# A change to a kernel

A Trainium2 kernel in raw Bass. Each change is traced through the code before it is run; then its result is given, and at the end why.

## The inputs

From the reference program:

~~~python
kernel_name = 'mk_conv_seq_d4_conv_nhwc96_r2_2deded'
~~~

The reference program's inputs, by name, type and shape:

~~~text
x: float32 [8, 64, 64, 48]
L0_conv_w_qkv: float32 [48, 144]
L0_conv_b_qkv: float32 [144]
L0_conv_w_ln: float32 [48, 48]
L0_conv_b_ln: float32 [48]
L0_conv_bn_gamma: float32 [48]
L0_conv_bn_beta: float32 [48]
L0_conv_bn_mean: float32 [48]
L0_conv_bn_var: float32 [48]
L0_conv_w1: float32 [1, 1, 96, 96]
L0_conv_b1: float32 [96]
L0_conv_w2: float32 [3, 3, 96, 96]
L0_conv_b2: float32 [96]
L0_conv_w3: float32 [1, 1, 96, 48]
L0_conv_b3: float32 [48]
L1_conv_dw_kernel: float32 [3, 3, 1, 48]
L1_conv_dw_bias: float32 [48]
L1_conv_pw_kernel: float32 [1, 1, 48, 48]
L1_conv_pw_bias: float32 [48]
L1_conv_gamma: float32 [48]
L1_conv_beta: float32 [48]
L1_conv_moving_mean: float32 [48]
L1_conv_moving_var: float32 [48]
L2_conv_Wr: float32 [48, 4]
L2_conv_br: float32 [4]
L2_conv_Wpw: float32 [4, 48, 192]
L2_conv_bpw: float32 [4, 192]
L2_conv_Wdw: float32 [4, 3, 3, 192]
L2_conv_bdw: float32 [4, 192]
L2_conv_Wpwl: float32 [4, 192, 48]
L2_conv_bpwl: float32 [4, 48]
L2_conv_g1: float32 [192]
L2_conv_b1: float32 [192]
L2_conv_m1: float32 [192]
L2_conv_v1: float32 [192]
L2_conv_g2: float32 [192]
L2_conv_b2: float32 [192]
L2_conv_m2: float32 [192]
L2_conv_v2: float32 [192]
L2_conv_g3: float32 [48]
L2_conv_b3: float32 [48]
L2_conv_m3: float32 [48]
L2_conv_v3: float32 [48]
L3_conv_dw_kernel: float32 [3, 3, 1, 48]
L3_conv_dw_bias: float32 [48]
L3_conv_pw_kernel: float32 [1, 1, 48, 48]
L3_conv_pw_bias: float32 [48]
L3_conv_gamma: float32 [48]
L3_conv_beta: float32 [48]
L3_conv_moving_mean: float32 [48]
L3_conv_moving_var: float32 [48]
~~~

## The kernel

This version passes the check below. Parts that the changes do not touch are left out, as marked.

~~~python
from contextlib import ExitStack
import concourse.bass as bass
from concourse import mybir
F32 = mybir.dt.float32
F32R = mybir.dt.float32r
ALU = mybir.AluOpType
ACT = mybir.ActivationFunctionType
AX = mybir.AxisListType
IMAGES, H, W, C = 8, 64, 64, 48
C2 = 2 * C
TOKENS = H * W
PAIRS = H // 2
HALF = TOKENS // 2
STEP = 2
RUN = PAIRS // STEP
EXPERTS = 4
M = 192
M1 = 128
M2 = M - M1
TAPS = 9
WP = W + 2
BANK = 512
CHUNKS = TOKENS // BANK
PCHUNKS = HALF // BANK
ROWS = BANK // W
Q_AT, X_AT, ONE_AT, K_AT, TOK = 0, C, 2 * C, 2 * C + 1, 3 * C + 1
ODD_AT = 64
# ... lines 28 to 31 left out
L0, L1, L3, L2 = 0, 1, 2, 3
# ... lines 33 to 40 left out
Y_DW, Y_DWB, Y_B1, Y_B3 = 0, 2 * TAPS, 2 * TAPS + 2, 2 * TAPS + 4
# ... lines 42 to 51 left out
class Ring:
# ... lines 53 to 55 left out
    def bank(self, k):
        return self.banks[k % 2]
    def take(self, pe, image, k):
        sem, each, nth = self.readers[k - 2]
        if k >= 2:
            pe.wait_ge(sem, image * each + nth)
        elif not self.first_free and (not isinstance(image, int) or image > 0):
            pe.wait_ge(sem, image * each)
        return self.banks[k % 2]
class Chain:
    def __init__(self, sem, each):
        self.sem, self.each = sem, each
    def begin(self, engine, image):
        self.engine, self.image, self.k = engine, image, 0
    def __call__(self, instruction):
        instruction.then_inc(self.sem, 1)
        self.k += 1
        self.engine.wait_ge(self.sem, self.image * self.each + self.k)
# ... lines 74 to 80 left out
def conv_chain_kernel(nc, a, out):
    ctx = ExitStack()
    with ctx:
# ... lines 84 to 146 left out
        h1b = sb("h1b", [128, PAIRS + 2, WP])
        dwa = sb("dwa", [128, H, W])
        dwb = sb("dwb", [128, PAIRS, W])
# ... lines 150 to 173 left out
        banks = [ctx.enter_context(nc.psum_tensor(f"bank{n}", [128, BANK], F32)) for n in range(8)]
# ... lines 175 to 182 left out
        rw_done, expand_done, project_done, l3_done, outt_done = (sem(n) for n in ("rw_done", "expand_done", "project_done", "l3_done", "outt_done"))
# ... lines 184 to 191 left out
        b_copied = {n: [sem(f"b{n}_copied{m}") for m in range(PCHUNKS)] for n in (L1, L3)}
# ... lines 193 to 197 left out
        h1b_ready, h1a_ready, h2_ready = (sem(n) for n in ("h1b_ready", "h1a_ready", "h2_ready"))
        v3_ready, ah3_ready, al3_ready = (sem(n) for n in ("v3_ready", "ah3_ready", "al3_ready"))
        sync_waits = sem("sync_waits")
        outc_ready, ot_ready, stored = sem("outc_ready"), sem("ot_ready"), sem("stored")
        attn_chain, attn2_chain = Chain(sem("attn_chain"), 7), Chain(sem("attn2_chain"), 2)
        weight_chain = Chain(sem("weight_chain"), 11)
        rk_ready, mean_sum, pc_ready = sem("rk_ready"), sem("mean_sum"), sem("pc_ready")
        project_weight_chain = Chain(sem("project_weight_chain"), 4)
        tap_step, x2_read = sem("tap_step"), sem("x2_read")
# ... lines 207 to 211 left out
        B_W3, B_L1, B_RW, B_HALO, B_E = 0, (4, 5, 6, 7), 8, 9, 10
        ring_b = Ring(banks[2:4], [(v_ready, PCHUNKS, n + 1) for n in range(PCHUNKS)]
# ... lines 214 to 236 left out
        BY_CONV1, BY_CONV2, BY_PROJECT = 0, CHUNKS, 2 * CHUNKS
# ... lines 238 to 255 left out
        LAST_STEPS = in_turn(0, 1) + in_turn(3) + in_turn(4) + in_turn(5)
        def last_value(n, t):
            return TAP_STEPS * LAST + LAST_STEPS.index((n, t)) + 1
        LAST = IMAGES - 1
# ... lines 260 to 266 left out
        def dyn_of(image):
            return dyn_last if image is LAST else dyn[:, :]
# ... lines 269 to 306 left out
        for par in range(2):
            half, apart = slice(par * C, (par + 1) * C), slice(par * ODD_AT, par * ODD_AT + C)
# ... lines 309 to 322 left out
        for r0, rows, src in ((U_BPW, EXPERTS, a["L2_conv_bpw"]), (U_BDW, EXPERTS, a["L2_conv_bdw"]),
                              (U_WDW, EXPERTS * TAPS, a["L2_conv_Wdw"].rearrange("e h w m -> (e h w) m"))):
# ... lines 325 to 339 left out
        H1B_WRITES, H1A_WRITES = 6, 8
# ... lines 341 to 344 left out
        def _(dve):
            for n, tile in enumerate(cleared_tiles):
                nc.vector.memset(tile[:], 0.0).then_inc(cleared, 1)
            steps = [0]
            def step(instruction, name=None):
                instruction.then_inc(prep_dve, 1)
                steps[0] += 1
                dve.wait_ge(prep_dve, steps[0])
                if name is not None:
                    marks[name] = steps[0]
# ... lines 355 to 390 left out
            for par in range(2):
                step(nc.vector.tensor_scalar(qkw[:, par * C2:(par + 1) * C2], wqk[:, :], mask_token[:, par:par + 1], None, ALU.mult))
# ... lines 393 to 401 left out
            def prepare_conv2():
# ... lines 403 to 407 left out
                step(nc.vector.tensor_copy(w2_row[:, :, :], w2_row_f.rearrange("p (t o) -> p t o", t=3)))
                for tile, rows in ((y1_parts, H + 2), (a_parts[L1], PAIRS + 2), (a_parts[L3], PAIRS + 2)):
                    edge = tile[:, :, :, :].bitcast(F32)
                    step(nc.vector.memset(edge[:, :, 0:rows:rows - 1, :], 0.0))
# ... lines 412 to 417 stand in the diff
                marks["conv2"] = steps[0]
            def prepare_norms():
                dve.wait_ge(prep_pe, 10)
                step(nc.vector.tensor_copy(col96[:, :], banks[7][0:P2, 0:T_ROWS]))
# ... lines 422 to 424 left out
            def prepare_pairs():
# ... lines 426 to 428 left out
                step(nc.vector.tensor_scalar(norm1[:, 0:M1], ident[:, :], invm[:, 0, 0:1], None, ALU.mult))
                step(nc.vector.tensor_scalar(norm1[0:M2, M1:M], ident[0:M2, 0:M2], invm[0:M2, 1, 0:1], None, ALU.mult))
                step(nc.vector.tensor_scalar(norm3[:, :], ident[0:C, 0:C], inv96[0:C, L2:L2 + 1], None, ALU.mult))
                dve.wait_ge(prep_pe, 12)
                for n, (layer, s0, pwb) in enumerate(((L1, T_S1, T_PWB1), (L3, T_S3, T_PWB3))):
# ... lines 434 to 446 left out
                marks["pairs"] = steps[0]
            def prepare_experts():
# ... lines 449 to 459 left out
                for half in range(2):
                    step(nc.vector.memset(mask_half[half * M2:(half + 1) * M2, half:half + 1], 1.0))
                for c in range(2):
# ... lines 463 to 466 left out
                    step(nc.vector.tensor_scalar(lin[:, Y_B1 + c, :], colm[:, c, U_BPW:U_BPW + EXPERTS], invm[:, c, 0:1], None, ALU.mult))
                    step(nc.vector.tensor_copy(lin_const[:, Y_DWB + c:Y_DWB + c + 1], shiftm[:, c, 1:2]))
                    step(nc.vector.tensor_copy(lin_const[:, Y_B1 + c:Y_B1 + c + 1], shiftm[:, c, 0:1]))
# ... lines 470 to 520 left out
            def depthwise_at(image, place, steps=slice(None)):
                if image is not None:
                    done = sum(steps_at[:place])
                    chosen = range(done, done + steps_at[place])[steps]
                    depthwise(image, chosen.start, chosen.stop)
            def depthwise(image, s0, s1):
                for s in range(s0, s1):
# ... lines 528 to 530 left out
                    if s == 0:
                        after(dve, stored, 16 * STORES * image)
                        dve.wait_ge(h1b_ready, H1B_WRITES * (image + 1))
# ... lines 534 to 543 left out
            def depthwise_last(chosen):
                for n, t in LAST_STEPS[chosen]:
                    taps, dst, c = last_unit(n)
                    weight = dyn_last[:, Y_DW + c * TAPS + t:Y_DW + c * TAPS + t + 1]
                    if t == 1 and n >= OTHER_UNITS:
                        dve.wait_ge(tap1_ready, (UNITS - 2) * LAST + n - 2)
                    if t == 0:
                        nc.vector.tensor_scalar(dst, taps[0], weight, dyn_last[:, Y_DWB + c:Y_DWB + c + 1],
                                                ALU.mult, ALU.add).then_inc(tap_step, 1)
                    else:
                        if (n, t - 1) in LAST_STEPS:
                            dve.wait_ge(tap_step, last_value(n, t - 1))
                        nc.vector.scalar_tensor_tensor(out=dst, in0=taps[t], scalar=weight,
                                                       in1=dst, op0=ALU.mult, op1=ALU.add).then_inc(tap_step, 1)
            def halo_out(f):
                bank = ring_b.bank(B_HALO)
                dve.wait_ge(expand_done, 13 * f + 1)
                for n, (half, r) in enumerate(((slice(0, M2), PAIRS + 1), (slice(M2, M1), 0))):
                    nc.vector.tensor_scalar(h1b[half, r, 1:W + 1], bank[half, n * W:(n + 1) * W],
                                            dyn_of(f)[half, Y_B1 + 1:Y_B1 + 2], 0.0, ALU.add, ALU.max).then_inc(h1b_ready, 1)
            def h1b_rows(f, n):
                par, g = n % 2, n // 2
                r0 = 1 + 2 * ROWS * g + par
                dve.wait_ge(expand_done, 13 * f + n + 2)
                nc.vector.tensor_scalar(h1b[:, r0:r0 + 2 * ROWS - 1:2, 1:W + 1],
                                        ring_b.bank(B_E + n)[:, :].rearrange("p (j w) -> p j w", w=W),
                                        dyn_of(f)[:, Y_B1 + 1:Y_B1 + 2], 0.0, ALU.add, ALU.max).then_inc(h1b_ready, 1)
            def conv1_out(image, f):
# ... lines 572 to 575 left out
                for k in range(CHUNKS + 1):
# ... lines 577 to 584 left out
                    nc.vector.tensor_tensor(y1_view(y1_h, k - 1), bank.rearrange("p (j w) -> p j w", w=W), y1_tokens(k - 1), ALU.max).then_inc(y1h_ready, 1)
# ... lines 586 to 622 left out
            def l3_low_part(b, m):
                dve.wait_ge(v3_ready, PCHUNKS * b + m + 1)
                dve.wait_ge(ah3_ready, PCHUNKS * b + m + 1)
                low_part(a_h[L3], a_l[L3], v, m).then_inc(al3_ready, 1)
# ... lines 627 to 637 left out
            def route(f):
                dve.wait_ge(rw_done, f + 1)
                nc.vector.scalar_tensor_tensor(out=rwz[:, :], in0=ring_b.bank(B_RW)[:, 0:EXPERTS], scalar=1.0 / TOKENS, in1=br[:, :],
# ... lines 641 to 646 left out
            def mix_weights(f):
                weight_chain.begin(dve, f)
                dve.wait_ge(rw_ready, f + 1)
                weight_chain(nc.vector.tensor_tensor(prod[:, :, :], lin[:, :, :], columns(rw[:, :], 0, [[0, Y_ALL], [1, EXPERTS]]), ALU.mult))
                weight_chain(nc.vector.tensor_reduce(dyn_of(f), prod[:, :, :], axis=AX.X, op=ALU.add))
                weight_chain(nc.vector.tensor_tensor(dyn_of(f), dyn_of(f), lin_const[:, :], ALU.add))
                mix(weight_chain, wk[:, :], wpw[:, :, :])
                parts = ((slice(0, M1), slice(0, M1)), (slice(E_OTHER, E_OTHER + M2), slice(M1, M)))
                for dst, src in parts:
                    weight_chain(nc.vector.tensor_copy(ew_h[:, dst], wk[:, src]))
                for dst, src in parts:
                    weight_chain(nc.vector.tensor_tensor(ew_l[:, dst], wk[:, src], ew_h[:, dst].bitcast(F32), ALU.subtract))
                weight_chain.end()
            def mix_project(f):
                project_weight_chain.begin(dve, f)
                mix(project_weight_chain, pk[:, :, :].rearrange("p c f -> p (c f)"),
                    wpl[:, :, :, :].rearrange("p e c f -> p e (c f)"))
                project_weight_chain.end()
            def project_weights():
                nc.vector.tensor_copy(pc[:, 0, :], pk[:, 0, :]).then_inc(pc_ready, 1)
                for half in range(2):
                    nc.vector.tensor_scalar(pc[:, 1 + half, :], pk[:, 1, :], mask_half[:, half:half + 1], None, ALU.mult)\
                        .then_inc(pc_ready, 1)
            def iteration(f, attn, back):
# ... lines 671 to 673 left out
                depthwise_at(back, BY_PROJECT)
                w3_out(f, PCHUNKS - 1)
                depthwise_at(back, BY_PROJECT + 1)
                l1_low_part(f, PCHUNKS - 1)
                depthwise_at(back, BY_PROJECT + 2)
                x2_low_part(f, 0)
                if back is not None:
                    l3_low_part(back, 0)
                depthwise_at(back, BY_PROJECT + 3)
                x2_low_part(f, 1)
                if back is not None:
                    depthwise_at(back, BY_PROJECT + 4)
                    l3_low_part(back, 1)
                    depthwise_at(back, BY_PROJECT + 5)
# ... lines 688 to 690 left out
                if back is not None:
                    l3_low_part(back, 2)
# ... lines 693 to 695 left out
                if back is not None:
                    l3_low_part(back, 3)
                x2_low_part(f, 3)
                if back is None:
# ... lines 700 to 707 stand in the diff
                else:
                    route(f)
                    mix_weights(f)
                    mix_project(f)
# ... lines 712 to 716 left out
                halo_out(f)
                norm_of_k(attn)
                h1b_rows(f, 0)
                conv1_weights(attn)
                h1b_rows(f, 1)
                conv1_out(attn, f)
            def last_iteration(f, back):
                conv2_out(f, back)
                depthwise_at(back, BY_PROJECT)
                w3_out(f, PCHUNKS - 1)
                depthwise_at(back, BY_PROJECT + 1)
                l1_low_part(f, PCHUNKS - 1)
                depthwise_at(back, BY_PROJECT + 2)
                x2_low_part(f, 0)
                l3_low_part(back, 0)
                depthwise_at(back, BY_PROJECT + 3)
                x2_low_part(f, 1)
                l3_low_part(back, 1)
                depthwise_at(back, BY_PROJECT + 4, steps=slice(0, 3))
                x2_low_part(f, 2)
                depthwise_at(back, BY_PROJECT + 4, steps=slice(3, None))
                depthwise_at(back, BY_PROJECT + 5, steps=slice(0, 1))
                mean_out(f)
# ... lines 740 to 759 stand in the diff
                depthwise_last(slice(fourth, None))
                for m in range(2, PCHUNKS):
                    l3_low_part(f, m)
            prepare_conv2()
            norms_begin(0)
            norms_of_q_begin(0)
            norms_of_q(0)
            norms_end(0)
            sums_apart(0)
# ... lines 769 to 774 stand in the diff
            iteration(0, 1, None)
            with dve.Fori(1, IMAGES - 1) as f:
                iteration(f, f + 1, f - 1)
            last_iteration(LAST, LAST - 1)
# ... lines 779 to 782 left out
        def x_rows(image):
            return a["x"][image].rearrange("(i j b) w c -> b j w i c", j=STEP, b=2)
        def load_x(sp, image):
            src = x_rows(image)
            wait(sp, conv2_done, CHUNKS * image)
            for at, of in ((X_AT, 0), (TOK + X_AT - ODD_AT, 0), (TOK + X_AT, 1)):
                for j in range(STEP):
                    dst = columns(tok[j * W:(j + 1) * W, :, :, :], at, [[2 * TOK, RUN], [1, C]])
                    sp.dma_start(dst, src[of, j]).then_inc(x_loaded, 16)
        def copy_beside(sp, n, m):
            r0, rows = m * ROWS, ROWS
            rest = C - 2 * SPARE
            below, above = slice(r0 + 2, r0 + rows + 2), slice(r0, r0 + rows)
            here, behind = slice(r0, r0 + rows), slice(r0 + 1, r0 + rows + 1)
            own, dst = a_parts[n][:, :, :, :].bitcast(F32), b_parts.bitcast(F32)
            for to, frm in ((own[C:ODD_AT, :, behind, :], own[0:SPARE, :, below, :]),
                            (own[P2:128, :, behind, :], own[SPARE:2 * SPARE, :, below, :]),
                            (dst[0:rest, :, here, :], own[2 * SPARE:C, :, below, :]),
                            (dst[rest:APART, :, here, :], own[ODD_AT:P2, :, above, :])):
                to, frm = (t.rearrange("p a h w -> p a (h w)") for t in (to, frm))
                sp.dma_start(to, frm).then_inc(b_copied[n][m], 16)
            for to, frm in ((dst[APART:APART + rest, :, here, :], own[2 * SPARE:C, :, below, :]),
                            (dst[APART + rest:128, :, here, :], own[ODD_AT:P2, :, above, :])):
                to, frm = (t.rearrange("p a h w -> p a (h w)") for t in (to, frm))
                sp.dma_start(to[:, :, 1:], frm[:, :, :-1]).then_inc(b_copied[n][m], 16)
        def copy_thirds(sp, image):
            wait(sp, edge_cleared, image + 1)
            for p in range(PIECES):
                rows = slice(1 + p * H // PIECES, 1 + (p + 1) * H // PIECES)
                first, second = (y1_parts[:, part, rows, :].bitcast(F32).rearrange("p h w -> p (h w)") for part in range(2))
                low = y1_l[:, rows, :].bitcast(F32).rearrange("p h w -> p (h w)")
                wait(sp, y1h_ready, CHUNKS * image + 2 * p + 2)
                sp.dma_start(second[0:C2, :], first[0:C2, :]).then_inc(apart_copied[p], 16)
# ... lines 816 to 819 left out
                sp.dma_start(first[C2:128, :], low[THIRD:2 * THIRD, :]).then_inc(apart_copied[p], 16)
# ... lines 821 to 824 left out
        def copy_x2(sp, f, half):
            chunks = PCHUNKS // 2 * (half + 1)
            wait(sp, x2h_ready, PCHUNKS * f + chunks)
            wait(sp, x2l_ready, PCHUNKS * f + chunks)
            if f is LAST and half == 1:
                wait(sp, x2_read, PCHUNKS // 2)
            else:
                wait(sp, project_done, 2 * (PCHUNKS * (f - 1) + chunks))
            rows = slice(half * PAIRS // 2, (half + 1) * PAIRS // 2)
            for par in range(2):
                for part in range(2):
                    dst = x2[par][part * C:(part + 1) * C, rows, :]
# ... lines 837 to 850 stand in the diff
                wait(sp, ah1_ready, PCHUNKS * f + chunks)
                wait(sp, al1_ready, PCHUNKS * f + chunks)
                wait(sp, conv2_done, CHUNKS * f + m + 2)
                copy_beside(sp, L1, m)
        def beside_l3(sp, b, l1_images, quarters=range(PCHUNKS)):
            for m in quarters:
                wait(sp, l1_done, PCHUNKS * l1_images - 3 + m)
                chunks = min(m + 2, PCHUNKS)
                wait(sp, ah3_ready, PCHUNKS * b + chunks)
                wait(sp, al3_ready, PCHUNKS * b + chunks)
                copy_beside(sp, L3, m)
        @block.sync
        def _(sp):
# ... lines 864 to 879 left out
            for n in (L1, L3):
# ... lines 881 to 888 left out
            def iteration(f, attn, back):
# ... lines 890 to 893 left out
                if back is not None:
                    beside_l3(sp, back, f + 1, (0,))
                copy_x2(sp, f, 0)
                if back is not None:
                    beside_l3(sp, back, f + 1, range(1, PCHUNKS))
                copy_x2(sp, f, 1)
                if back is not None:
                    store(sp, back)
# ... lines 902 to 904 left out
            with sp.Fori(1, IMAGES - 1) as f:
                iteration(f, f + 1, f - 1)
            beside_l1(sp, LAST, range(PCHUNKS))
            beside_l3(sp, LAST - 1, IMAGES, (0,))
            copy_x2(sp, LAST, 0)
# ... lines 910 to 918 stand in the diff
            nc.gpsimd.memset(ident[:, :], 0.0).then_inc(masks_ready, 1)
            nc.gpsimd.memset(gram_mask[:, :], 0.0).then_inc(masks_ready, 1)
            pool.wait_ge(masks_ready, 2)
            nc.gpsimd.affine_select(out=ident[:, :], in_=ident[:, :], compare_op=ALU.not_equal, fill=1.0,
# ... lines 923 to 930 left out
            def split_y1(image):
                zeros = y1_l.bitcast(F32)
                for k in range(POOL_CHUNKS):
# ... lines 934 to 941 left out
                    if k % 2 == 0:
                        r0 = 1 + 2 * ROWS * (k // 2)
                        nc.gpsimd.memset(zeros[:, r0:r0 + 2 * ROWS, 0:WP:WP - 1], 0.0).then_inc(y1l_edges, 1)
            scale_k(0)
            split_y1(0)
            with pool.Fori(1, IMAGES) as image:
# ... lines 948 to 950 left out
        def _(pe):
# ... lines 952 to 966 left out
            def prepare_columns():
                pe.wait_ge(loaded, 16 * len(loads))
                nc.tensor.transpose(banks[7][0:P2, 0:T_ROWS], tab96[:, :], ident[0:T_ROWS, 0:T_ROWS]).then_inc(prep_pe, 1)
                nc.tensor.transpose(banks[6][:, 0:U_ROWS], tab192[:, 0:M1], ident[0:U_ROWS, 0:U_ROWS]).then_inc(prep_pe, 1)
                for half in range(2):
                    nc.tensor.matmul(banks[6][half * M2:(half + 1) * M2, 64:64 + U_ROWS], tab192[:, M1:M],
                                     ident[0:U_ROWS, 0:U_ROWS], start=True, stop=True).then_inc(prep_pe, 1)
            def prepare_biases():
                pe.wait_ge(prep_dve, marks["columns"])
                for n, (layer, t) in enumerate(((L1, T_DWB1), (L3, T_DWB3))):
                    nc.tensor.matmul(banks[7][0:P2, 64 + n:65 + n], pw[layer][0:C, :], col96[0:C, t:t + 1],
                                     start=True, stop=True).then_inc(prep_pe, 1)
            def transpose_x(image, chunks):
                for n in chunks:
# ... lines 981 to 998 left out
            def attention_sums(image, runs):
                bank = ring_a.bank(A_G)
                if runs.start == 0:
                    ring_a.take(pe, image, A_G)
                    pe.wait_ge(k_scaled, image + 1)
                for i in runs:
                    for par, at in enumerate((0, ODD_AT)):
                        last = nc.tensor.matmul(bank[at:at + C, 0:SUMS], token(par, i, K_AT, C), token(par, i, X_AT, SUMS),
# ... lines 1007 to 1019 left out
            def conv1(image, f):
                for k in range(CHUNKS + 1):
                    if image is not None and k < CHUNKS:
                        if k == 0:
                            pe.wait_ge(q_scaled, image + 1)
                        par, i0 = k % 2, 4 * (k // 2)
                        bank = ring_a.take(pe, image, A_XQ + k)
                        for m in range(4):
                            last = nc.tensor.transpose(bank[0:C2, m * 128:(m + 1) * 128],
                                                       token(par, i0 + m, Q_AT, C2), ident[:, :])
                        last.then_inc(xqt_done, 1)
                    if image is not None and k > 0:
# ... lines 1032 to 1034 left out
                        if f is not None and k <= 2:
                            after(pe, outc_ready, PCHUNKS * (f - 1) + 2 * k)
                        pe.wait_ge(xq_ready, CHUNKS * image + k)
                        nc.tensor.matmul(bank[0:C2, :], w1_cur[:, :], xq[:, (k - 1) % 2, :], start=True, stop=True)\
# ... lines 1039 to 1045 stand in the diff
                    piece = min((k + 1) // 2, PIECES - 1)
                    def pixels(kh, kw):
                        return slice(k * ROWS + kh, k * ROWS + kh + ROWS), slice(kw, kw + W)
                    if k % 2 == 1 or k == 0:
                        pe.wait_ge(apart_copied[piece], 48 * (image + 1))
                    for part, wgt in enumerate((w2_l, w2_h)):
                        for t in range(TAPS):
                            rows, cols = pixels(t // 3, t % 3)
                            nc.tensor.matmul(bank[0:C2, :], wgt[:, t, :], y1_parts[:, part, rows, cols],
                                             start=part + t == 0, stop=False)
                    if k % 2 == 1 or k == 0:
                        pe.wait_ge(shifts_copied[piece], 32 * (image + 1))
                    for kh in range(3):
                        rows, cols = pixels(kh, 0)
                        last = nc.tensor.matmul(bank[0:C2, :], w2_row[:, kh, :], y1_l[:, rows, cols], start=False, stop=kh == 2)
# ... lines 1061 to 1066 stand in the diff
                rows = y2[m % 2].rearrange("p (j b w) -> p j b w", b=2, w=W)
                for par in range(2):
                    last = nc.tensor.matmul(bank[par * ODD_AT:(par + 1) * ODD_AT, :], w3p[:, :], rows[:, :, par, :], start=True, stop=True)
                    last.then_inc(w3_done, 1)
            def pair_conv(image, layer, ring, places, done, chunks):
                for m in chunks:
                    if layer == L3 and (m % 2 or image is LAST - 1 and m == 0):
# ... lines 1074 to 1078 left out
                    rows = slice(m * ROWS, (m + 1) * ROWS)
                    for n, (wgt, part) in enumerate(((wt_h, 0), (wt_l, 0), (wt_h, 1))):
                        own, beside = a_parts[layer][:, part, 1:PAIRS + 1, :], b_parts[:, part, :, :]
                        for kw in range(3):
                            nc.tensor.matmul(bank[0:P2, :], wgt[layer][:, kw, :], own[:, rows, kw:kw + W],
                                             start=n + kw == 0, stop=False)
                        nc.tensor.matmul(bank[0:P2, :], wgt[layer][:, 3, :], beside[:, rows, 1:W + 1], start=False, stop=False)
                        last = nc.tensor.matmul(bank[0:P2, :], wgt[layer][:, 4, :], beside[:, rows, 2:W + 2], start=False, stop=n == 2)
                    last.then_inc(done, 1)
            def routing(image):
                bank = ring_b.take(pe, image, B_RW)
                pe.wait_ge(mean_ready, image + 1)
                nc.tensor.matmul(bank[:, 0:EXPERTS], mean_b[:, :], wr[:, :], start=True, stop=True).then_inc(rw_done, 1)
            def expand_rows(out_ap, at, par, rows, start, stop):
                src = x2[par][:, rows, 1:W + 1]
                nc.tensor.matmul(out_ap, ew_h[:, at:at + M1], src, start=start, stop=False)
                return nc.tensor.matmul(out_ap, ew_l[:, at:at + M1], src, start=False, stop=stop)
            def expand_halo(image):
                pe.wait_ge(weight_chain.sem, weight_chain.each * (image + 1))
                pe.wait_ge(x2_copied, 16 * X2_COPIES * (image + 1))
                bank = ring_b.take(pe, image, B_HALO)
                half = PAIRS // 2
                expand_rows(bank[:, 0:W], E_OTHER, 0, slice(half, half + 1), True, True)
                expand_rows(bank[:, W:2 * W], E_BOTTOM, 1, slice(half - 1, half), True, True).then_inc(expand_done, 1)
            def expand(image, n):
                bank = ring_b.take(pe, image, B_E + n)
                par, g = n % 2, (n if n < 4 else n - 4) // 2
                parts = (((E_OTHER, g), (E_BOTTOM, g + 2)) if n < 4 else ((0, g),))
                for part, (at, g) in enumerate(parts):
                    last = expand_rows(bank[:, :], at, par, slice(g * ROWS, (g + 1) * ROWS), part == 0, part == len(parts) - 1)
                last.then_inc(expand_done, 1)
            def last_taps(image, chosen):
                pe.wait_ge(diag_ready, TAPS)
                pe.wait_ge(h1a_ready, H1A_WRITES * (image + 1))
                for nth in chosen:
                    n, b = PE_CHUNKS[nth], PE_BANKS[nth]
                    if b == 4:
                        pe.wait_ge(outc_ready, PCHUNKS * (LAST - 1) + 2)
                    for t in range(TAPS):
                        r0 = n * ROWS + t // 3
                        last = nc.tensor.matmul(banks[b][:, :], tap_diag[:, t * 128:(t + 1) * 128],
                                                h1a[:, r0:r0 + ROWS, t % 3:t % 3 + W], start=t == 0, stop=t == TAPS - 1)
                    last.then_inc(taps_done, 1)
            def project_x2(bank, m):
                rows = slice(m * ROWS, (m + 1) * ROWS)
                nc.tensor.matmul(bank[0:P2, :], pick[:, :], x2[1][:, rows, 1:W + 1], start=True, stop=False)
                return nc.tensor.matmul(bank[0:C, :], pick[:, ODD_AT:P2], x2[0][:, rows, 1:W + 1], start=False, stop=False)
            def project(image, chunks, begun=False):
                for m in chunks:
                    bank = banks[PROJECT_BANKS[m]] if begun else ring_d.take(pe, image, D_P + m)
                    if m == 0:
                        pe.wait_ge(pc_ready, 3 * image + 3)
                    pe.wait_ge(h2_ready, UNITS * image + (LAST_FINISHED if image is LAST else FINISHED)[m])
                    first = dwa[:, :, :].rearrange("p (j b) w -> p j b w", b=2)[:, m * ROWS:(m + 1) * ROWS]
                    m2 = m % 2
                    other = dwb[:, :, :].rearrange("p (j b) w -> p j b w", b=2)[:, m2 * ROWS:(m2 + 1) * ROWS]
                    if not begun:
                        project_x2(bank, m)
                    for n, (part, src) in enumerate(((0, first), (1 + m // 2, other))):
                        for par in range(2):
                            last = nc.tensor.matmul(bank[par * ODD_AT:par * ODD_AT + C, :], pc[:, part, :], src[:, :, par, :],
                                                    start=False, stop=n == 1)
                            if n == 1:
                                last.then_inc(project_done, 1)
            def out_tokens(image, chunks):
                for n in chunks:
# ... lines 1145 to 1150 left out
            def l1(image, chunks):
                pair_conv(image, L1, ring_b, B_L1, l1_done, chunks)
            def l3(image, chunks):
                pair_conv(image, L3, ring_d, D_L3, l3_done, chunks)
            def out_and_l3(image):
                for m in range(2, PCHUNKS):
                    out_tokens(image, (m - 2,))
# ... lines 1158 to 1164 stand in the diff
                    nc.tensor.matmul(banks[7][:, 128:128 + C], ones[0:C, :], norm3[:, :], start=True, stop=True).then_inc(prep_pe, 1)
                    for n in range(2):
                        rows, cols = slice(0, (M1, M2)[n]), slice(n * M1, (M1, M)[n])
                        nc.tensor.matmul(banks[7][0:C2, 192 + cols.start:192 + cols.stop], ones[rows, 0:C2], norm1[rows, cols],
                                         start=True, stop=True).then_inc(prep_pe, 1)
                if back is not None:
                    project(back, (0,))
                w3(f, PCHUNKS - 1)
                l1(f, (0, 1))
                if back is not None:
                    project(back, (1,))
                transpose_x(attn, range(4))
                if back is not None:
# ... lines 1178 to 1181 left out
                    project(back, (2, 3))
# ... lines 1183 to 1204 left out
                expand(f, 0)
                expand(f, 1)
                conv1(attn, f)
            def last_iteration(f, back):
                conv2(f)
                project(back, (0,))
                w3(f, PCHUNKS - 1)
                l1(f, (0, 1))
                project(back, (1,))
                l1(f, (2, 3))
                for m in (2, 3):
# ... lines 1216 to 1224 stand in the diff
                    expand(f, 2 * m + 4)
                    expand(f, 2 * m + 5)
                    out_tokens(back, (m - 1,))
                out_tokens(back, (PCHUNKS - 1,))
                last_taps(f, (0, 1))
                project(f, (0, 1))
                last_taps(f, (2,))
                project(f, (2, 3))
                l3(f, (0, 1))
                out_and_l3(f)
            transpose_x(0, range(4))
            attention_scores(0, range(8))
            attention_sums(0, range(RUN))
# ... lines 1238 to 1245 stand in the diff
            last_iteration(LAST, LAST - 1)
        @block.scalar
        def _(act):
# ... lines 1249 to 1251 left out
            def x_out(image, chunks):
                for n in chunks:
# ... lines 1254 to 1256 left out
            def scores_out(image, groups):
                for n in groups:
                    act.wait_ge(qk_done, 8 * image + n + 1)
                    src = ring_a.bank(A_QK + n)[:, 0:4 * C2].rearrange("p (m b s c) -> p m b s c", m=2, b=2, s=2)
                    for s, at in enumerate((Q_AT, K_AT)):
# ... lines 1262 to 1290 left out
            def first_tap(image, n):
# ... lines 1292 to 1294 left out
                nc.scalar.activation(dst, tap_input(n, 0), ACT.Identity, bias=dyn[:, Y_DWB + c:Y_DWB + c + 1],
                                     scale=dyn[:, Y_DW + c * TAPS:Y_DW + c * TAPS + 1]).then_inc(tap1_ready, 1)
            def last_first_tap(n):
                taps, dst, c = last_unit(n)
                nc.scalar.activation(dst, taps[0], ACT.Identity, bias=dyn_last[:, Y_DWB + c:Y_DWB + c + 1],
                                     scale=dyn_last[:, Y_DW + c * TAPS:Y_DW + c * TAPS + 1]).then_inc(tap1_ready, 1)
            def last_finish(n):
                _, dst, _ = last_unit(n)
                act.wait_ge(tap_step, last_value(n, TAPS - 1))
                nc.scalar.activation(dst, dst, ACT.Relu).then_inc(h2_ready, 1)
            def taps_out(nth):
                n, b = PE_CHUNKS[nth], PE_BANKS[nth]
                act.wait_ge(taps_done, nth + 1)
                nc.scalar.activation(dwa[:, n * ROWS:(n + 1) * ROWS, :], banks[b][:, :].rearrange("p (j w) -> p j w", w=W),
                                     ACT.Relu, bias=dyn_last[:, Y_DWB:Y_DWB + 1]).then_inc(h2_ready, 1)
            def finish_unit(image, n):
                _, dst, _, _ = unit(n)
                act.wait_ge(tap_step, step_value(image, n, TAPS - 1))
                nc.scalar.activation(dst, dst, ACT.Relu).then_inc(h2_ready, 1)
            def conv2_slope(f, back):
# ... lines 1315 to 1317 left out
                for k in range(CHUNKS):
# ... lines 1319 to 1323 left out
                    nc.scalar.activation(y2[(k // 2) % 2][:, (k % 2) * BANK:(k % 2 + 1) * BANK],
                                         ring_c.bank(C_2 + k)[0:C2, :], ACT.Identity, bias=b2s[:, 0:1], scale=SLOPE)\
# ... lines 1326 to 1336 left out
            def high_part(hi, src, m):
                return nc.scalar.activation(hi[:, m * ROWS + 1:(m + 1) * ROWS + 1, 1:W + 1],
                                            src[:, m % 2, :].rearrange("p (j w) -> p j w", w=W), ACT.Relu)
            def project_affine(b, l1_images, m):
                act.wait_ge(project_done, 2 * (PCHUNKS * b + m + 1))
                if m < 2:
                    act.wait_ge(al1_ready, PCHUNKS * l1_images + m - 1)
                else:
                    act.wait_ge(al3_ready, PCHUNKS * b + m - 1)
                bank = banks[PROJECT_BANKS[m]] if b is LAST - 1 and m >= 2 else ring_d.bank(D_P + m)
                src, bias = bank[0:P2, :], dyn_of(b)[0:P2, Y_B3:Y_B3 + 1]
                nc.scalar.activation(v[:, m % 2, :], src, ACT.Relu, bias=bias).then_inc(v3_ready, 1)
                nc.scalar.activation(a_h[L3][:, m * ROWS + 1:(m + 1) * ROWS + 1, 1:W + 1],
                                     src.rearrange("p (j w) -> p j w", w=W), ACT.Relu, bias=bias).then_inc(ah3_ready, 1)
            def l1_out(f, chunks):
                for m in chunks:
# ... lines 1353 to 1355 left out
                    nc.scalar.activation(x2_m[:, m % 2, :], ring_b.bank(B_L1[m])[0:P2, :], ACT.Identity,
                                         bias=conv_bias[:, 0:1], scale=inv96[:, L1:L1 + 1],
                                         accum_out=msum[:, m:m + 1]).then_inc(x2_ready, 1)
                    act.wait_ge(x2_ready, PCHUNKS * f + m + 1)
                    nc.scalar.activation(x2_h[:, m * ROWS:(m + 1) * ROWS, :], x2_m[:, m % 2, :].rearrange("p (j w) -> p j w", w=W), ACT.Copy)\
# ... lines 1361 to 1364 left out
            def l3_out(b, chunks):
                for m in chunks:
                    act.wait_ge(l3_done, PCHUNKS * b + m + 1)
                    nc.scalar.activation(outc_of(b)[:, m * BANK:(m + 1) * BANK], l3_bank(m)[0:P2, :], ACT.Identity,
                                         bias=conv_bias[:, 1:2], scale=inv96[:, L3:L3 + 1]).then_inc(outc_ready, 1)
            def l3_and_tokens_out(b, chunks):
                for m in chunks:
                    l3_out(b, (m,))
                    tokens_out(b, (m - 1,))
            def tokens_out(b, chunks):
                for n in chunks:
                    act.wait_ge(outt_done, 4 * b + n + 1)
# ... lines 1377 to 1382 stand in the diff
                act.wait_ge(expand_done, 13 * f + n + 2)
                nc.scalar.activation(h1a[:, r0:r0 + 2 * ROWS - 1:2, 1:W + 1],
                                     ring_b.bank(B_E + n)[:, :].rearrange("p (j w) -> p j w", w=W), ACT.Relu,
                                     bias=dyn_of(f)[:, Y_B1:Y_B1 + 1]).then_inc(h1a_ready, 1)
            def iteration(f, attn, back):
                conv2_slope(f, back)
                if back is not None:
                    project_affine(back, f + 1, 0)
# ... lines 1391 to 1398 left out
                if back is not None:
                    project_affine(back, f + 1, 1)
# ... lines 1401 to 1404 left out
                if back is not None:
                    finish_unit(back, 5)
                    project_affine(back, f + 1, 2)
                l1_out(f, (3,))
                if back is not None:
                    project_affine(back, f + 1, 3)
# ... lines 1411 to 1424 left out
                act.wait_ge(weight_chain.sem, weight_chain.each * (f + 1))
                conv1_slope(attn, f)
            def last_iteration(f, back):
                conv2_slope(f, back)
                project_affine(back, f + 1, 0)
# ... lines 1430 to 1432 left out
                finish_unit(back, 3)
                l1_out(f, (1,))
                project_affine(back, f + 1, 1)
                l1_out(f, (2, 3))
# ... lines 1437 to 1446 stand in the diff
                    nc.scalar.activation(tap_diag[:, t * 128:(t + 1) * 128], ident[:, :], ACT.Copy,
                                         scale=dyn_last[:, Y_DW + t:Y_DW + t + 1]).then_inc(diag_ready, 1)
                for m in range(1, PCHUNKS):
                    l3_out(back, (m,))
# ... lines 1451 to 1460 left out
                taps_out(1)
                last_finish(3)
                project_affine(f, IMAGES, 0)
# ... lines 1464 to 1475 stand in the diff
            root_of_q(0)
            root_of_k(0)
            conv1_slope(0, None)
# ... lines 1479 to 1483 left out
            with act.Fori(1, IMAGES - 1) as f:
                iteration(f, f + 1, f - 1)
            last_iteration(LAST, LAST - 1)
def kernel(**inputs):
# ... lines 1488 to 1497 left out
    out = nc.dram_tensor("out_dram", (IMAGES, H, W, C), _mybir.dt.float32, kind="ExternalOutput").ap()
    conv_chain_kernel(nc, args, out)
    return _run(nc, [arrays], core_ids=[0]).results[0]["out_dram"]
~~~

## The check

Each version is built for the chip and then run in the instruction-level simulator with its race detector on. The run must end, and the outputs must be finite and agree with the reference within bounds. A version can fail by a data race, a semaphore race, a deadlock, NaN or inf, wrong values, a read of memory that it has not written, or a refusal by the build. The simulator fills memory that was never written with NaN and refuses most reads of bytes that still belong to an earlier tile.

## Change 1, to the kernel above

~~~diff
--- before.py
+++ after.py
@@ -412,6 +412,7 @@
                     step(nc.vector.memset(edge[:, :, :, 0:WP:WP - 1], 0.0))
                 for tile in (wt_h[L1], wt_h[L3], wt_l[L1], wt_l[L3]):
                     step(nc.vector.memset(tile[:, :, :].bitcast(F32), 0.0))
+            def prepare_places():
                 step(nc.vector.memset(beside_f, 0.0))
                 step(nc.vector.memset(h1b[:, 0:PAIRS + 2:PAIRS + 1, :], 0.0))
                 step(nc.vector.memset(h1b[:, :, 0:WP:WP - 1], 0.0))
@@ -700,8 +701,8 @@
                     sums_apart(attn)
                     route(f)
                     sums_out(attn)
+                    mix_weights(f)
                     norms_of_q(attn)
-                    mix_weights(f)
                     mix_project(f)
                     project_weights()
                     norms_end(attn)
@@ -740,20 +741,21 @@
                 x2_low_part(f, 3)
                 depthwise_at(back, BY_PROJECT + 5, steps=slice(1, 4))
                 route(f)
-                depthwise_at(back, BY_PROJECT + 5, steps=slice(4, None))
+                depthwise_at(back, BY_PROJECT + 5, steps=slice(4, 5))
                 mix_weights(f)
+                depthwise_at(back, BY_PROJECT + 5, steps=slice(5, None))
+                dve.wait_ge(h1b_ready, H1B_WRITES * f + 4)
+                h1b_rows(f, 2)
+                h1b_rows(f, 3)
+                mix_project(f)
                 l3_low_part(back, 2)
-                halo_out(f)
-                h1b_rows(f, 0)
-                l3_low_part(back, 3)
-                for n in range(1, 4):
-                    h1b_rows(f, n)
-                mix_project(f)
                 dve.wait_ge(project_done, 2 * PCHUNKS * f)
                 project_weights()
                 dve.wait_ge(h1b_ready, H1B_WRITES * (f + 1))
                 third, fourth = LAST_STEPS.index((4, 5)), LAST_STEPS.index((4, 8))
-                depthwise_last(slice(0, third))
+                depthwise_last(slice(0, 4))
+                l3_low_part(back, 3)
+                depthwise_last(slice(4, third))
                 l3_low_part(f, 0)
                 depthwise_last(slice(third, fourth))
                 l3_low_part(f, 1)
@@ -769,6 +771,7 @@
             sums_out(0)
             norm_of_k(0)
             conv1_weights(0)
+            prepare_places()
             conv1_out(0, None)
             prepare_norms()
             prepare_pairs()
@@ -837,14 +840,16 @@
                     src = y1_parts[par * ODD_AT:par * ODD_AT + C, part, PAIRS + 1 + rows.start:PAIRS + 1 + rows.stop, :]
                     dst, src = (t.bitcast(F32).rearrange("p h w -> p (h w)") for t in (dst, src))
                     sp.dma_start(dst, src).then_inc(x2_copied, 16)
-        def store(sp, image, chunks=range(4)):
+        def store(sp, image, chunks=range(4), steps=range(STEP)):
             wait(sp, ot_ready, 4 * image + chunks.stop)
+            store_chunks(sp, image, chunks, steps)
+        def store_chunks(queue, image, chunks, steps):
             dst = out[image].rearrange("(i j b) w c -> j b w i c", j=STEP, b=2)
             runs = slice(chunks.start * RUN // 4, chunks.stop * RUN // 4)
-            for j in range(STEP):
+            for j in steps:
                 src = ot_of(image)[j * W:(j + 1) * W, :].rearrange("p (b i c) -> p b i c", b=2, c=C)
                 for par in range(2):
-                    sp.dma_start(dst[j, par][:, runs, :], src[:, par, runs, :]).then_inc(stored, 16)
+                    queue.dma_start(dst[j, par][:, runs, :], src[:, par, runs, :]).then_inc(stored, 16)
         def beside_l1(sp, f, quarters):
             for m in quarters:
                 chunks = min(m + 2, PCHUNKS)
@@ -910,9 +915,9 @@
             copy_x2(sp, LAST, 1)
             beside_l3(sp, LAST - 1, IMAGES, range(1, PCHUNKS))
             store(sp, LAST - 1)
-            beside_l3(sp, LAST, IMAGES)
-            store(sp, LAST, range(3))
-            store(sp, LAST, range(3, 4))
+            beside_l3(sp, LAST, IMAGES, range(PCHUNKS - 1))
+            store(sp, LAST, range(2))
+            store(sp, LAST, range(2, 4), steps=(0,))
             sp.wait_ge(stored, 16 * STORES * (IMAGES + 1))
         @block.gpsimd
         def _(pool):
@@ -1039,7 +1044,7 @@
                             .then_inc(conv1_done, 1)
                     for n in expand_beside[k] if f is not None else ():
                         expand(f, n)
-            def conv2(image):
+            def conv2(image, first=False):
                 pe.wait_ge(edge_cleared, image + 1)
                 for k in range(CHUNKS):
                     bank = ring_c.take(pe, image, C_2 + k)
@@ -1061,6 +1066,10 @@
                     last.then_inc(conv2_done, 1)
                     if k >= 2 and k % 2 == 0:
                         w3(image, k // 2 - 1)
+                    if first and k == 0:
+                        prepare_columns()
+                    if first and k == 1:
+                        prepare_biases()
             def w3(image, m):
                 bank = ring_b.take(pe, image, B_W3 + m)
                 pe.wait_ge(y2_ready, CHUNKS * image + 2 * m + 2)
@@ -1158,7 +1167,7 @@
                     l3(image, (m,))
                 out_tokens(image, (PCHUNKS - 2, PCHUNKS - 1))
             def iteration(f, attn, back):
-                conv2(f)
+                conv2(f, first=back is None)
                 if back is None:
                     pe.wait_ge(prep_dve, marks["pairs"])
                     pe.wait_ge(wt_placed, 16 * WT_COPIES)
@@ -1216,9 +1225,12 @@
                     project_x2(banks[PROJECT_BANKS[m]], m).then_inc(x2_read, 1)
                 l3(back, (0,))
                 routing(f)
-                project(back, (2, 3), begun=True)
+                project(back, (2,), begun=True)
                 expand_halo(f)
-                for n in range(6):
+                for n in range(4):
+                    expand(f, n)
+                project(back, (3,), begun=True)
+                for n in range(4, 6):
                     expand(f, n)
                 for m in range(1, PCHUNKS):
                     l3(back, (m,))
@@ -1238,8 +1250,6 @@
             attention_gather(0)
             attention_weights(0, None)
             conv1(0, None)
-            prepare_columns()
-            prepare_biases()
             iteration(0, 1, None)
             with pe.Fori(1, IMAGES - 1) as f:
                 iteration(f, f + 1, f - 1)
@@ -1377,6 +1387,17 @@
                     src = columns(ring_d.bank(D_OUT[n])[:, :], 0, [[ODD_AT, 2], [P2, 4], [1, C]])
                     dst = columns(ot_of(b), 4 * n * C, [[RUN * C, 2], [C, 4], [1, C]])
                     nc.scalar.activation(dst, src, ACT.Copy).then_inc(ot_ready, 1)
+            def first_h1b_rows(f):
+                bias = dyn_of(f)[:, Y_B1 + 1:Y_B1 + 2]
+                act.wait_ge(expand_done, 13 * f + 1)
+                for n, (half, r) in enumerate(((slice(0, M2), PAIRS + 1), (slice(M2, M1), 0))):
+                    nc.scalar.activation(h1b[half, r, 1:W + 1], ring_b.bank(B_HALO)[half, n * W:(n + 1) * W], ACT.Relu,
+                                         bias=bias[half, :]).then_inc(h1b_ready, 1)
+                for n in range(2):
+                    act.wait_ge(expand_done, 13 * f + n + 2)
+                    nc.scalar.activation(h1b[:, 1 + n:2 * ROWS + n:2, 1:W + 1],
+                                         ring_b.bank(B_E + n)[:, :].rearrange("p (j w) -> p j w", w=W), ACT.Relu,
+                                         bias=bias).then_inc(h1b_ready, 1)
             def h1a_rows(f, n):
                 par, g = n % 2, (n - 4) // 2
                 r0 = 1 + 2 * ROWS * g + par
@@ -1437,10 +1458,11 @@
                 l3_out(back, (0,))
                 route(f)
                 finish_unit(back, 4)
+                act.wait_ge(weight_chain.sem, weight_chain.each * (f + 1))
+                first_h1b_rows(f)
                 finish_unit(back, 5)
                 project_affine(back, f + 1, 2)
                 project_affine(back, f + 1, 3)
-                act.wait_ge(weight_chain.sem, weight_chain.each * (f + 1))
                 h1a_rows(f, 4)
                 h1a_rows(f, 5)
                 for t in range(TAPS):
@@ -1464,12 +1486,16 @@
                 project_affine(f, IMAGES, 1)
                 last_finish(4)
                 taps_out(2)
+                project_affine(f, IMAGES, 2)
                 last_finish(5)
-                project_affine(f, IMAGES, 2)
                 project_affine(f, IMAGES, 3)
+                act.wait_ge(al3_ready, PCHUNKS * IMAGES)
+                copy_beside(act, L3, PCHUNKS - 1)
                 l3_out(f, (0,))
                 l3_and_tokens_out(f, range(1, PCHUNKS))
                 tokens_out(f, (PCHUNKS - 1,))
+                act.wait_ge(ot_ready, 4 * IMAGES)
+                store_chunks(act, f, range(2, 4), (1,))
             x_out(0, range(4))
             scores_out(0, range(8))
             fourth_powers(0)
~~~

### Trace

**Step 1. Hunks in order.**
1. `prepare_conv2` is split; `prepare_places` takes the `beside_f` and `h1b` edge memsets and `marks["conv2"]`.
2. First iteration, DVE: `mix_weights` moves ahead of `norms_of_q`.
3. Last iteration, DVE: halo and expand chunks 0, 1 leave; a wait on `h1b_ready` appears; `mix_project`, `l3_low_part(back, 2)` and `(back, 3)` move.
4. `prepare_places()` is called after `conv1_weights(0)`.
5. `store` is split into `store_chunks`, with `steps`.
6. SP tail: L3 quarter 3 and half of the last stores leave.
7. PE: `conv2(first)`, with columns after k=0 and biases after k=1; the old calls are removed.
8. PE last: project 3 moves behind expands 0 to 3.
9. ACT: `first_h1b_rows`, called after `finish_unit(back, 4)`.
10. ACT tail: `project_affine(f, 2)` before `last_finish(5)`, then `copy_beside` and `store_chunks`.

**Step 2. Preparation on DVE.** Does anything need the moved memsets earlier? The h1b edges are first read by depthwise of image 0, in iteration 1, behind `h1b_ready`. DVE performs each memset with `step`, which waits for its completion before it goes on to `conv1_out(0)`. `marks["conv2"]` is now a larger count, reached only after attention 0. Its waiters, if any, are in omitted lines. No printed PE line up to `conv1(0, None)` waits on it, and the norm-to-weights work needs only x and attention. This closes on printed lines only.

**Step 3. Columns inside conv2.** `prepare_norms` waits `prep_pe` 10, `prepare_pairs` 12. Four increments come from columns and two from biases, so six precede them in omitted lines, and that order is kept. DVE order is `conv1_out(0)`, then `prepare_norms`. Can PE reach columns? conv2 k=0 needs `edge_cleared`, `apart_copied[0]` and `shifts_copied[0]`, fed by conv1 output; k=1 needs piece 1. The first two ring banks await conv1's readers, not conv2's. Columns follow k=0, the wait on `marks["columns"]` follows k=1, and only k=2 needs a reader of conv2. If `edge_cleared` comes from conv1's output code, which is omitted, there is no cycle.

Does the bank get overwritten? Columns write banks 6 and 7. Ring b is `banks[2:4]`. `last_taps` waits `outc_ready` for b == 4, and conv1 waits `outc_ready` at k=1, 2, counts 2 and 4. That fits odd L3 chunks lying in conv1's ring, banks 4 and 5, with ring_d at 6 and 7. The ring definitions are omitted, but on this reading conv2's chunk 0 is not touched. DVE's read of bank 7 precedes the bias matmul through `marks["columns"]`, so no PUSM-side collision arises.

Correction of a word: that is a PSUM collision. The Trainium skill says two engines on one bank and quadrant raise an error, and the mark separates them.

Removing the early `marks["columns"]` wait also removes an order for w2 weights. DVE wrote those before conv1_out, and `apart_copied` is reached through SP's wait on `y1h_ready`, so the order remains.

**Step 4. `mix_weights` before `norms_of_q`.** It waits `rw_ready`, made by ACT's route. Could ACT first wait for `norms_of_q`? In the steady branch DVE already runs `route(f)`, `mix_weights(f)`, `mix_project(f)` together before `norm_of_k` and the omitted 712-716. ACT's order is largely one body for both branches, though 1411-1424 are omitted. No printed cycle.

**Step 5. ACT writes h1b (f=7, back=6).** Operands: bank halves 0:64 and 64:128 go to the same partitions, with `bias[half, :]` matching; rows `1 + n:2 * ROWS + n:2` give 1..15 and 2..16, eight rows each, equal to the DVE form. ACT may read PSUM and Relu with bias equals add then max. RAW: ACT waits `weight_chain` for dyn_last and `expand_done` 92, 93, 94.

WAR: does DVE still read h1b for image 6? ACT first waits `finish_unit(back, 4)` and the complete weight chain, which DVE issues after step 4 of the last place. The remaining steps, from 5, come after units 0 and 1, whose `dwb` output takes h1b; unit 5 is a `dwa` unit, reading h1a, as the `taps_out`/`last_taps` pair for dwa suggests. The unit table is omitted; the count ordering of `tap_step` closes the rest.

**Step 6. Expand ring.** `h1b_ready` base is 42. ACT increments to 43, 44 (halo), 45, 46. DVE waits `H1B_WRITES * f + 4` = 46 before its rows 2 and 3 raise it to 47, 48. So the semaphore has one writer at a time. PE: expand 1 needs halo read (44), expand 2 needs 45, expand 3 needs 46, expand 4 needs 47, expand 5 needs 48. DVE reads chunks 2 and 3 after `expand_done` 95 and 96, which are issued before project 3. Banks alternate 2 and 3, and each rewrite waits for its reader.

**Step 7. Cycle around project 2 and 3.** Project 2 needs `FINISHED[2]`. If that is unit 4's count, ACT supplies it before `first_h1b_rows`. DVE finishes unit 4 by `slice(4, 5)` or in the steps after `mix_weights`, both before the new wait. Project 3 needs `finish_unit(back, 5)`, after ACT's h1b work, which needs only expands 0 and 1. DVE runs unit 5's steps before waiting at 46. Acyclic.

Next DVE does `l3_low_part(back, 2)`: `v3_ready` comes from `project_affine(back, 2)`, whose wait is `al3_ready` 25. Chunk 3 waits 26, already met by low part 1. Then `project_done` 56 equals 2·4·7, met by project 3, and protects dwb and pc.

**Step 8. `depthwise_last(slice(0, 4))` before low part 3.** Could it wait for ACT, which may be blocked on `l3_out(back, 2)`? LAST_STEPS begins with `in_turn(0, 1)`; the tap1 wait is only for `n >= OTHER_UNITS`, paired with `n - 2`, hence units 2 upward. The first four entries need only own taps. L3 of back then gets `al3_ready` 28.

**Step 9. ACT tail.** `project_affine(f, 2)` needs `project_done` 62 and `al3_ready` 29. Project 2 needs `LAST_FINISHED[2]`; if that demanded `last_finish(5)` ACT would hang. PE issues `last_taps(f, (2,))` directly before project 2, and unit 5 is the fourth dwa block, needed by m=3; `last_finish(4)` and `taps_out(2)` both precede. The constant is omitted, so this remains the largest doubt about a hang.

`copy_beside(act, L3, 3)`: `al3_ready` 32 implies `ah3_ready` 32, since DVE waited for it before the low part. Old readers of b_parts: ACT has itself waited `l3_done` for back chunk 3 and earlier `l1_done`. Written rows 25..32 of a_parts are disjoint from quarter 2's 17..24. Six DMAs still add 96 to `b_copied[L3][3]`, as the six copies from SP would, and the previous image's 96 was consumed before `l3_done`.

**Step 10. Stores.** SP: range(2) gives 4 DMAs, steps (0,) gives 2, ACT 2. Eight, as before, so the final total is unchanged. Runs 0..7 and 8..15 with j=0, 1 cover the image. ACT waits `ot_ready` 32 before its DMA, so issue order is not relied on. The skill says DMAs issued from SP and ACT are both HWDGE, so the queue is legal.

**Step 11. Weighing.** No printed line yields a failure. The riskiest new access is ACT's write of h1b while DVE finishes image 6; `act.wait_ge(weight_chain.sem, ...)` after `finish_unit(back, 4)` closes it. Remaining doubts include the omitted LAST_FINISHED, any waiters of `marks["conv2"]` and the unit table. The forecast is a pass.

Verdict before the run: it passes the check (chance of passing: 77 in 100).

### Result

The version passed the check. It also gave the right result on a Trainium2 chip.

## Why change 1 passed

A near version failed with a data race:

~~~text
RaceCondition: Single-core race (core 0)
WRITE(dwb) without proper synchronization with prior op READ(dwb) which is PE instruction #3679, but this WRITE is only synchronized with PE instructions through #3676.
Prior Instruction I-3915 :  PE Matmult out=[dt.float32@bank5_set:[[512, 48], [1, 512]]] in=[dt.float32@dwb_set+1024:[[2048, 128], [128, 8], [1, 64]], dt.float32@pc_set+96:[[144, 128], [1, 48]]] start_tensor_calc=False stop_tensor_calc=True tile_size=(128, 64) tile_position=(0, 0)  update:S[project_done]++1
[cut]
~~~

From that version to this one:

~~~diff
--- before.py
+++ after.py
@@ -748,14 +748,13 @@
                 h1b_rows(f, 2)
                 h1b_rows(f, 3)
+                mix_project(f)
                 l3_low_part(back, 2)
+                dve.wait_ge(project_done, 2 * PCHUNKS * f)
+                project_weights()
                 dve.wait_ge(h1b_ready, H1B_WRITES * (f + 1))
                 third, fourth = LAST_STEPS.index((4, 5)), LAST_STEPS.index((4, 8))
                 depthwise_last(slice(0, 4))
                 l3_low_part(back, 3)
-                depthwise_last(slice(4, 10))
-                mix_project(f)
-                dve.wait_ge(project_done, 2 * PCHUNKS * f)
-                project_weights()
-                depthwise_last(slice(10, third))
+                depthwise_last(slice(4, third))
                 l3_low_part(f, 0)
                 depthwise_last(slice(third, fourth))
~~~

Easiest to break was the last image's first write to the rows of `dwb` that PE still reads for image 6. `project` chunk 3 moved behind `expand(f, n)` 0 to 3, so PE reads `dwb` later. The line that holds is `dve.wait_ge(project_done, 2 * PCHUNKS * f)`: 2·4·7 = 56, the last increment of image 6's chunk 3. It stands before `depthwise_last(slice(0, 4))`.

The near version put it after `depthwise_last(slice(4, 10))`. Its message names a PE read at `dwb_set+1024` with `pc_set+96`: row 16 and part 2, so chunk 3. The write was ordered only through PE #3676. The writer's line is cut; likely it is in `slice(0, 4)`. Before it DVE has only `l3_low_part(back, 2)`, which reaches `project_done` 54 through `v3_ready`, and `expand_done` 96, which precedes chunk 3. After it, `l3_low_part(back, 3)` carries `project_done` 56 through `project_affine`, so `slice(4, 10)` would be ordered.

The rule comes from the code and the message: a rewrite must be ordered behind the last reader, as by a wait on its count or on one that carries it. The Trainium skill adds that engines synchronise only through semaphores.

The trace in hindsight. The forecast was right. Step 7 decided it: "`project_done` 56 equals 2·4·7, met by project 3, and protects dwb and pc". It did not go on to ask which writes stand behind that wait, and step 11 ranked the `h1b` write above it.

One remark of step 2 is unsupported and likely false: that `marks["conv2"]` "is now a larger count". The moved memsets still come directly before the mark. Most of the functions now called ahead of them also run inside `Fori`, where the fixed counts of `step` would not serve, so the value is likely the same and only reached later. The recounts hold: `h1b_ready` 42 to 48, `expand_done` 92 to 96, `al3_ready` 25, 26, 28, 29 and 32, `project_done` 62, eight last-image stores.

Steps 2 to 9 lean on left-out lines: any waiters of `marks["conv2"]`, ring tables, ACT's order, units, `FINISHED`, `OTHER_UNITS`, `LAST_FINISHED`. The pass settles the hang doubts for this version, and the chip result was right.

To carry over. When a PE block that reads a shared buffer is moved later, or the next image's writes earlier, check that the writer waits for the count of that block's last matmul, or for one that carries it, before its first write to what that block reads; a wait on an earlier chunk does not cover it.
